# A change to a kernel

A Trainium2 kernel in raw Bass. Each change is traced through the code before it is run; then its result is given, and at the end why.

## The inputs

From the reference program:

~~~python
kernel_name = 'mk_gnn_resnorm_d4_gnn_r16_048ff0'
~~~

The reference program's inputs, by name, type and shape:

~~~text
x: float32 [6250, 256]
src: int32 [106250]
dst: int32 [106250]
edge_weight: float32 [106250]
edge_weight1: float32 [106250, 1]
L0_gnn_weight: float32 [32, 256]
L0_gnn_gamma: float32 [256]
L0_gnn_beta: float32 [256]
L1_gnn_Wq: float32 [256, 256]
L1_gnn_bq: float32 [256]
L1_gnn_Wk: float32 [256, 256]
L1_gnn_bk: float32 [256]
L1_gnn_Wv: float32 [256, 256]
L1_gnn_bv: float32 [256]
L1_gnn_Wo: float32 [256, 256]
L1_gnn_bo: float32 [256]
L2_gnn_W1: float32 [256, 256]
L2_gnn_a1_src: float32 [4, 64]
L2_gnn_a1_dst: float32 [4, 64]
L2_gnn_b1: float32 [256]
L2_gnn_ln_g: float32 [256]
L2_gnn_ln_b: float32 [256]
L2_gnn_W2: float32 [256, 256]
L2_gnn_a2_src: float32 [1, 256]
L2_gnn_a2_dst: float32 [1, 256]
L2_gnn_b2: float32 [256]
L3_gnn_W: float32 [256, 256]
L3_gnn_b: float32 [256]
L3_gnn_gamma: float32 [256]
L3_gnn_beta: float32 [256]
~~~

## The kernel

This version passes the check below. Parts that the changes do not touch are left out, as marked.

~~~python
import concourse.bass as bass
from concourse import mybir
from contextlib import ExitStack
F32 = mybir.dt.float32
I32 = mybir.dt.int32
BF16 = mybir.dt.bfloat16
ALU = mybir.AluOpType
ACT = mybir.ActivationFunctionType
AX = mybir.AxisListType
N, E, D = 6250, 106250, 256
NT = -(-N // 128)
NP = NT * 128
G = 16
NB = -(-((E + 127 * NT) // 128) // G)
TC = -(-NB * G // 128)
# ... lines 16 to 24 stand in the diff
SLOT = [264, 520, 264, 264, 264]
WIDTH = [256, 512, 261, 257, 256]
VALS = [0, 256, 0, 0, 0]
SUMS = [256, 264, 261, 257, 256]
# ... lines 29 to 35 left out
OHS = 16
GRP = 7
XS = 3 * GRP
CHUNK = 4
NCH = -(-NT // CHUNK)
# ... lines 41 to 46 left out
OCT_SIGN = [[1, 1, 1, 1, 1, 1, 1, 1], [1, -1, 1, -1, 1, -1, -1, 1], [1, -1, -1, 1, 1, 1, -1, -1],
            [1, 1, -1, -1, 1, -1, 1, -1], [1, -1, -1, -1, -1, 1, 1, 1], [1, 1, -1, 1, -1, -1, -1, 1],
# ... lines 49 to 55 stand in the diff
    return sum(TS[m] // 4 for m in range(L) if HEADS[m] == 0)
def summed(L):
    return sum(TS[:L])
def past(L):
    return sum(NBS[1:L])
def late(L):
    return sum(NBS[2:L])
def fours(L):
    return sum(TS[1:L]) // 4
# ... lines 65 to 71 stand in the diff
    return NT * sum(m in BY_TILE[name] for m in range(L))
def group_loads(L, g):
    per = lambda m, k: 0 if m == 2 else 1 + (m == 0 and k == NT // GRP - 1)
    done = 16 * sum(per(m, k) for m in range(min(L, 3)) for k in range(g, NT // GRP, 3) if g < 3)
# ... lines 76 to 78 left out
def group_stores(L, g):
    per = lambda m, k: (1, 1, 0)[m]
    return 16 * (sum(per(m, k) for m in range(L) for k in range(g % 3, NT // GRP, 3)) +
                 sum(per(L, k) for k in range(g % 3, g + 1, 3)))
# ... lines 83 to 88 stand in the diff
    if isinstance(value, int) and value <= 0:
        return
    eng.wait_ge(sem, value)
def gate(eng, sem, value):
    wait(eng, sem, value)
    eng.nop(nofuse=True)
def gnn_kernel(nc, a, out):
    ctx = ExitStack()
    with ctx:
        def sb(name, shape, dt=F32):
            return ctx.enter_context(nc.sbuf_tensor(name, shape, dt))
        def sem(name):
            return ctx.enter_context(nc.semaphore(name))
        def dram(name, shape, dt=F32):
            return nc.dram_tensor(name, shape, dt).ap()
        src_p = dram("src_p", (EP,), I32)
        dst_p = dram("dst_p", (EP,), I32)
        ew_p = dram("ew_p", (EP,))
# ... lines 107 to 112 left out
        g1_t = dram("g1_t", (NP, 261))
        g2_t = dram("g2_t", (NP, 257))
        xs_t = dram("xs_t", (NP, D))
# ... lines 116 to 121 stand in the diff
        ring = sb("ring", [128, 64 * 264])
        aux = sb("aux", [128, 4096])
        relx = sb("relx", [128, 1024])
        oht = sb("oht", [128, 2, G * 128], BF16)
        ohc = sb("ohc", [128, OHS, 128])
# ... lines 127 to 132 stand in the diff
        sc = sb("sc", [128, 2, 128])
        fw = sb("fw", [128, 128])
# ... lines 135 to 145 left out
        ident = sb("ident", [128, 128])
        iota = sb("iota", [128, 128])
# ... lines 148 to 150 left out
        half = sb("half", [128, 1])
# ... lines 152 to 155 left out
        cols = sb("cols", [128, 2, 4])
        bn = sb("bn", [128, 2, 4])
        rden = sb("rden", [128, NT, 8])
        dcol = sb("dcol", [128, NT])
        lnst = sb("lnst", [128, 16, 12])
        psum = ctx.enter_context(nc.psum_tensor("bank", [128, 8 * 512], F32))
        banks = [psum[:, 512 * k:512 * k + 512] for k in range(8)]
        agp, qe = banks[0:4], banks[4:6]
        qe4 = [psum[:, 2048:3072], psum[:, 3072:4096]]
        AGP = [8, 3, 4, 4, 8]
# ... lines 166 to 170 left out
        upper = lambda v_: v_.bitcast(BF16)[..., 1::2]
        acc3 = acc[:, :].rearrange("p (n w) -> p n w", w=AW)
# ... lines 173 to 178 stand in the diff
        accb = acc[:, :].bitcast(BF16)
        q_at = lambda n, part: accb[:, 2 * AW * (n + 1) + D * part:2 * AW * (n + 1) + D * part + D]
# ... lines 181 to 189 left out
        def view(*shape, dt=F32):
            size = 1
            for s in shape:
                size *= s
            v = rflat[:, at[0]:at[0] + size]
            at[0] += size
            assert at[0] <= 64 * 264
            if dt is not F32:
                v = v.bitcast(dt)
            if len(shape) == 2:
                v = v.rearrange("p (u v) -> p u v", u=shape[0])
            if len(shape) == 3:
                v = v.rearrange("p (u v w) -> p u v w", u=shape[0], v=shape[1])
            return v
# ... lines 204 to 228 left out
        raw_s = view(TC, 128, dt=I32)
        raw_d = view(TC, 129, dt=I32)
        ewr = view(TC, 128)
        valid = view(TC, 128)
        srcr = view(TC, 128)
        relr = view(TC, 128)
        lt = view(TC, 128)
        fl = view(2, TC)
        sneg = view(T)
# ... lines 238 to 243 stand in the diff
        vrow = sb("vrow", [128, 256])
        wmore = sb("wmore", [128, 7, 256])
# ... lines 246 to 253 left out
        X = view(XS, 256)
# ... lines 255 to 259 left out
        pre = view(2, 256)
        preT = view(2, 256)
        po1 = view(4, 264)
        at[0] = 0
# ... lines 264 to 269 stand in the diff
        s_const = sem("const_ready")
# ... lines 271 to 278 stand in the diff
        s_prep_t = sem("prep_transposed")
        s_mk = sem("masks_made")
        s_mkst = sem("masks_stored")
        s_same = sem("same_loaded")
        shared_sems = {k: sem(k) for k in ("staged", "added", "wready")}
        PASS = []
        for L in range(5):
# ... lines 286 to 311 left out
            NODE.append({"wl": s_wl, **by_tile, **{k: sem(f"n_{k}{P}") for k in names}})
# ... lines 313 to 336 left out
            return tiles_of(L, b) < GS[L]
        def batch_at(L, i, o):
# ... lines 339 to 349 stand in the diff
        @block.sync
        def _(sp):
# ... lines 352 to 354 left out
            C6 = 6 * 128
# ... lines 356 to 366 left out
            row = lambda v: v.rearrange("(o e) -> o e", o=1)
            for dst_v, name in ((dst_p, "dst"), (src_p, "src"), (ew_p, "edge_weight")):
                sp.dma_start(flat(dst_v[0:E]), flat(a[name])).then_inc(s_copy, 16)
            sp.dma_start(row(dst_p[E:EP]), padi[0:1, 1, 0:EP - E]).then_inc(s_copy, 16)
            sp.dma_start(row(src_p[E:EP]), padi[0:1, 0, 0:EP - E]).then_inc(s_copy, 16)
            sp.dma_start(row(ew_p[E:EP]), zrow[0:1, 0:EP - E]).then_inc(s_copy, 16)
# ... lines 373 to 378 stand in the diff
                p, H, G = PASS[L], HEADS[L], GS[L]
                R = G * H
                if L == 0:
                    sp.dma_start(mk1[0:C6, :].rearrange("(c p) w -> p c w", p=128), mkr[:, 0:6, :])\
                        .then_inc(s_mkst, 16)
                    sp.dma_start(mk1[C6:T, :], mkr[0:T - C6, 6, :]).then_inc(s_mkst, 16)
                    sp.dma_start(relb_t[0:C6, :].rearrange("(c p) e -> p c e", p=128), relr_b[:, 0:6, :])\
                        .then_inc(s_mkst, 16)
                    sp.dma_start(relb_t[C6:T, :], relr_b[0:T - C6, 6, :]).then_inc(s_mkst, 16)
# ... lines 388 to 394 stand in the diff
                        line = relb_t[ds(b * G, G), :].rearrange("t e -> (t e)").rearrange("(o w) -> o w", o=1)
                        sp.dma_start(relb[L], line.to_broadcast([128, G * 128])).then_inc(p["rx"], 16)
                    rel_row(0)
                if L == 1:
                    sp.dma_start(same, same_t[:].rearrange("(o e) -> o e", o=1).to_broadcast([128, T])).then_inc(s_same, 16)
                col = lambda v: v.rearrange("(k p) -> p k", p=128)
                bc = lambda v, w, n: v.rearrange("(o w) -> o w", o=1).to_broadcast([n, w])
                def load(dst_v, src_v):
                    sp.dma_start(dst_v, src_v).then_inc(q["wl"], 16)
# ... lines 404 to 470 left out
                group = lambda v, g, m: v[128 * GRP * g:128 * (GRP * g + m), :].rearrange("(t p) w -> p t w", p=128)
                NG = NT // GRP
# ... lines 473 to 483 left out
                def store_group(g):
                    st = q[f"st{g % 3}" if L < 3 else f"st{L - 3}"]
                    sp.wait_ge(q["xn"], through("xn", L) + GRP * g + GRP)
                    sp.nop(nofuse=True)
                    if L == 4 and g == NG - 1:
                        sp.dma_start(group(out, g, GRP - 1), slots(g, GRP - 1)).then_inc(st, 16)
                        sp.dma_start(out[N - last:N, :], X49[0:last, NT - 1, :]).then_inc(st, 16)
                    else:
                        sp.dma_start(group(keep, g, GRP), slots(g, GRP)).then_inc(st, 16)
# ... lines 493 to 499 stand in the diff
                    sp.nop(nofuse=True)
                    load_group(g)
# ... lines 502 to 512 stand in the diff
                    sp.wait_ge(q["po"], through("po", L) + n + 1)
                    sp.nop(nofuse=True)
                    if L == 0:
                        sp.dma_start(kv_t[rws, :], po[:, n % 4, :]).then_inc(ps, 16)
# ... lines 517 to 532 left out
                if L < 3:
                    for r in range(4):
                        sp.wait_ge(q[f"ps{r}"], table_stores(L, NT - 1 - (NT - 1 - r) % 4))
                barrier(sp)
        @block.gpsimd
# ... lines 538 to 546 stand in the diff
            g_.memset(selh[:, :, :], 0.0)
            g_.memset(sel_b[:, :], 0.0)
# ... lines 549 to 561 left out
            ones_where(sel_b[:, :].rearrange("p (h t) -> p h t", h=8)[:, :, 1:], [[-G, 8], [-1, G]])
# ... lines 563 to 571 stand in the diff
            g_.memset(epsc[:, :], EPS)
# ... lines 573 to 578 left out
            fetch(dsel_i[0:64, :], a["dst"], s0_i[0:64, 0:1]).then_inc(s_sel, 16)
            g_.memset(acc[:, :], 0.0)
# ... lines 581 to 587 stand in the diff
            for L in range(5):
                p, W = PASS[L], WIDTH[L]
                g_.tensor_copy(stage[:, 0, :], src_c[:, 0:G]).then_inc(p["staged"], 1)
                def gathers(i, s):
# ... lines 592 to 598 left out
                    for g in range(4):
# ... lines 600 to 603 left out
                        for j in range(4):
                            slot = (s % SETS[L]) * G + 4 * g + j
# ... lines 606 to 617 left out
                if L == 1:
# ... lines 619 to 622 left out
                    weigh_four(NB - 1)
                else:
# ... lines 625 to 631 stand in the diff
                            pool.wait_ge(q[f"ld{n // GRP}"], group_loads(L, n // GRP))
                            pool.wait_ge(q["wl"], loaded(L))
                            pool.nop(nofuse=True)
                        g_.tensor_tensor(X49[:, n, :], X49[:, n, :], vrow[:, :], ALU.add).then_inc(q["xb"], 1)
# ... lines 636 to 673 left out
        def _(act):
            barrier(act)
            for L in range(5):
                p, H, G = PASS[L], HEADS[L], GS[L]
                R = G * H
# ... lines 679 to 691 left out
                if H:
# ... lines 693 to 713 left out
                    def chain(i, o, scores, sums):
# ... lines 715 to 745 left out
                        R = n * H
                        act.activation(first_in[:, par, 0:1], turned[L][par][:, 0:1], ACT.Copy)
                        act.activation(first_in[:, par, 1:2], turned[L][par][:, 0:1], ACT.Identity, scale=-1.0,
                                       bias=onesm[:, 0:1])
# ... lines 750 to 756 left out
                        if L == 3:
                            act.activation(wcol[:, par, 0:n], m0[:, 128:128 + n], ACT.Copy)
                            act.activation(rg[:, rset * G:rset * G + n, 256], m0[:, 128:128 + n], ACT.Identity, scale=0.0,
                                           bias=onesm[:, 0:1])
# ... lines 761 to 763 left out
                        act.activation(corr[:, par, 0:H], m1[:, ONES[L]:ONES[L] + H], ACT.Identity, scale=first_in[:, par, 0:1],
                                       bias=first_in[:, par, 1:2]).then_inc(p["w"], 1)
# ... lines 766 to 799 stand in the diff
                    def bend(c):
                        for k in range(2):
                            ins = act.activation(zT(c, k), zT(c, k), ACT.Tanh if L == 0 else ACT.Relu,
                                                 bias=bn[:, k, 3:4], scale=bn[:, k, 2:3])
# ... lines 804 to 808 left out
                for s in range(NT + 12):
# ... lines 810 to 822 left out
                    if n is not None and L > 2:
                        act.wait_ge(q["nm"], through("nm", L) + n + 1)
                        act.activation(X49[:, n, :], X49[:, n, :], ACT.Identity, scale=lnst[:, n % 16, 10:11],
                                       bias=lnst[:, n % 16, 11:12]).then_inc(q["xn"], 1)
                    n = tiles(s, 7)
                    if n is not None and L == 3:
                        act.wait_ge(q["x3t"], n + 1)
                        wait(act, q["y"], n - 1)
                        act.activation(x3T[:, n % 2, :], banks[n % 2][:, 0:256], ACT.Copy).then_inc(q["x3c"], 1)
# ... lines 832 to 838 stand in the diff
                        act.wait_ge(q["xt"], through("xt", L) + n + 1)
                        wait(act, q["pj"], through("pj", L) + n - 1)
# ... lines 841 to 863 left out
        def _(pe):
            mm = nc.tensor.matmul
            tr = nc.tensor.transpose
# ... lines 867 to 875 left out
            def to_row(bank, vec):
                for c in range(TC):
                    w = min(128, T - 128 * c)
                    ins = mm(banks[bank + c // 4][0:1, 128 * (c % 4):128 * (c % 4) + w], vec[0:w, c:c + 1],
                             ident[0:w, 0:w], start=True, stop=True)
# ... lines 881 to 895 stand in the diff
            pe.wait_ge(s_pd, 7)
            to_row(2, fl[:, 0, :])
            to_row(6, fl[:, 1, :]).then_inc(s_pp, 1)
            barrier(pe)
            for L in range(5):
                p, H, G = PASS[L], HEADS[L], GS[L]
                R, HW = G * H, H * (G + 1)
                pe.sem_inc(p["agg"], 16 * AHEAD[L])
                rg = rings[L]
                vo, width, AB = VALS[L], SUMS[L], AGP[L]
                m0, m1, head, tail, ones_at = M0[L], M1[L], HEAD[L], TAIL[L], ONES[L]
                q = NODE[L]
                if L in (0, 1, 3):
                    pe.wait_ge(q["wl"], loaded(L))
                    for m in range({0: 3, 1: 1, 3: 1}[L]):
                        if m >= 2:
                            pe.wait_ge(q["wc"], m - 1)
                        for kc in range(2):
                            for oc in range(2):
                                ins = tr(banks[2 + m % 2][:, 256 * kc + 128 * oc:256 * kc + 128 * oc + 128],
                                         wraw[L][:, 2 * m + oc, 128 * kc:128 * kc + 128], ident[:, :])
# ... lines 917 to 922 stand in the diff
                        b = i * 4 + rset
                        for k in range(G):
                            slot = rset * G + k
# ... lines 926 to 931 left out
                else:
# ... lines 933 to 997 left out
                    def batch(i, o, scores, sums):
# ... lines 999 to 1003 left out
                        R, HW = n * H, H * (n + 1)
# ... lines 1005 to 1090 left out
                barrier(pe)
                if L == 0:
# ... lines 1093 to 1122 stand in the diff
                        c, j = divmod(n, CHUNK)
# ... lines 1124 to 1130 stand in the diff
                        pe.wait_ge(q["pre"], through("pre", L) + n + 1)
                        wait(pe, q["ptc"], n - 1)
# ... lines 1133 to 1190 left out
        def _(dve):
# ... lines 1192 to 1205 left out
            v.tensor_scalar(cnt[0:64, 0:1], cnt[0:64, 0:1], -1.0, 0.0, ALU.add, ALU.max)
            dve.drain()
# ... lines 1208 to 1213 stand in the diff
            v.tensor_scalar(dsel_f[0:64, :], dsel_f[0:64, :], thr[0:64, 0:1], None, ALU.is_lt)
            dve.drain()
# ... lines 1216 to 1264 left out
            tt(valid[:, :, :], iota[:, :].unsqueeze(1).to_broadcast([128, TC, 128]),
               nv[:, :].unsqueeze(2).to_broadcast([128, TC, 128]), ALU.is_lt)
# ... lines 1267 to 1272 stand in the diff
            tt(srcr[:, :, :], srcr[:, :, :], valid[:, :, :], ALU.mult).then_inc(s_pd, 1)
            def keep_columns(which):
                for c7 in range(TC):
# ... lines 1276 to 1282 stand in the diff
            v.tensor_copy(relr[:, :, :], raw_d[:, :, 0:128])
            v.tensor_scalar(vt[:, :], bt[:, :], -128.0, 1.0, ALU.mult, ALU.add)
# ... lines 1285 to 1302 left out
            v.tensor_scalar(lt[:, :, :], raw_d[:, :, 0:128], float(LOOPS2), LN2, ALU.is_lt, ALU.mult)
            dve.drain()
# ... lines 1305 to 1311 stand in the diff
                v.tensor_copy(lrow[0:1, j, 512:T], banks[3 + 4 * j][0:1, 0:T - 512])
            dve.drain()
# ... lines 1314 to 1324 left out
            offs = [[dve.alloc_register(f"add_at{par}_{k}") for k in range(16)] for par in range(2)]
            for L in range(5):
                p, H, G = PASS[L], HEADS[L], GS[L]
                R, HW = G * H, H * (G + 1)
                width = SUMS[L]
                if L == 0:
                    dve.sem_inc(p["added"], 8)
                rg = rings[L]
# ... lines 1333 to 1335 left out
                if L == 0:
                    dve.wait_ge(q["wl"], loaded(L))
                    for j in range(8):
                        kc, pp = j // 4, 32 * (j % 4)
# ... lines 1340 to 1355 left out
                if L in (1, 2):
                    Hn = HEADS[L + 1]
                    for kc in range(2):
                        for s_, av in ((0, as_b), (1, ad_b)):
                            tt(wtmp, wproj[:, kc, 0:256], av, ALU.mult)
                            dve.drain()
                            v.tensor_reduce(wproj[:, kc, 256 + Hn * s_:256 + Hn * s_ + Hn],
                                            wtmp.rearrange("p (h d) -> p h d", h=Hn), AX.X, ALU.add)
# ... lines 1364 to 1370 stand in the diff
                    win = acc[:, ds(window_at(half, k % 16), width)]
                    dve.wait_ge(p["agg"], b * G + (k + 1 + 16 * AHEAD[L]))
                    dve.wait_ge(p["added"], b * G + (k + 8 + summed(L)))
                    if L == 1:
                        v.scalar_tensor_tensor(win, win, same[:, ds(b * G + k, 1)], agp[k % AGP[L]][:, 0:width],
                                               ALU.mult, ALU.add).then_inc(p["added"], 1)
                    else:
                        tt(win, win, agp[k % AGP[L]][:, 0:width], ALU.add).then_inc(p["added"], 1)
# ... lines 1379 to 1395 stand in the diff
                        hot_four(g)
# ... lines 1397 to 1403 left out
                else:
# ... lines 1405 to 1437 left out
                    def scores_of(b, rset, use, par):
                        n = tiles_of(L, b)
                        R = n * H
# ... lines 1441 to 1504 left out
                    def ch1(b, par, ub):
                        R = tiles_of(L, b) * H
# ... lines 1507 to 1514 left out
                    def ch2(b, par):
                        G_, last = tiles_of(L, b), short(L, b)
                        R, HW = G_ * H, H * (G_ + 1)
# ... lines 1518 to 1539 left out
                    def ch3(b, par):
                        R = tiles_of(L, b) * H
# ... lines 1542 to 1705 left out
                if L in (1, 2, 3):
# ... lines 1707 to 1713 left out
                    if L == 1:
                        tt(rden[:, :, 0:H], rden[:, :, 0:H], dens, ALU.mult)
# ... lines 1716 to 1761 stand in the diff
                    dve.drain()
# ... lines 1763 to 1773 left out
                slot = (lambda n: X[:, n % XS, :]) if L < 3 else (lambda n: X49[:, n, :])
# ... lines 1775 to 1869 left out
~~~

## The check

Each version is built for the chip and then run in the instruction-level simulator with its race detector on. The run must end, and the outputs must be finite and agree with the reference within bounds. A version can fail by a data race, a semaphore race, a deadlock, NaN or inf, wrong values, a read of memory that it has not written, or a refusal by the build. The simulator fills memory that was never written with NaN and refuses most reads of bytes that still belong to an earlier tile.

## Change 1, to the kernel above

~~~diff
--- before.py
+++ after.py
@@ -16,9 +16,12 @@
 T = 128 * TC
 GS = [G, G, 2 * G, 2 * G, G]
 NBS = [-(-NB * G // n) for n in GS]
-TS = 5 * [NB * G]
 ROWS = -(-E // 128)
 EP = (ROWS + 1) * 128
+NBD = -(-ROWS // G)
+TD = NBD * G
+NBT = [NBD, NB, NB, NB, NBD]
+TS = [n * G for n in NBT]
 AW = 264
 SETS = [4, 2, 4, 4, 4]
 AHEAD = [2, 2, 4, 4, 4]
@@ -49,7 +52,7 @@
             [1, 1, 1, -1, -1, 1, -1, -1], [1, -1, 1, 1, -1, -1, 1, -1]]
 ds = bass.ds
 def uses(L, k):
-    return len(range(k // 4, NB, SETS[L]))
+    return len(range(k // 4, NBT[L], SETS[L]))
 def ring_base(L, k):
     return sum(64 * uses(m, k) for m in range(L) if k < 4 * SETS[m])
 def made_before(L):
@@ -65,7 +68,7 @@
 def weighed(L):
     return (0, 0, NB, NB + TS[2] // 4)[L]
 def staged(L):
-    return (NB + 1) * L
+    return sum(NBT[m] + 1 for m in range(L))
 def masks(L, par):
     return sum(16 * (HEADS[m] + 1) * len(range(par, NBS[m], 2)) for m in range(1, L))
 def through(name, L):
@@ -83,6 +86,8 @@
 def table_stores(L, n):
     per = (2, 1, 1, 0, 0)
     return 16 * (sum(per[m] * len(range(n % 4, NT, 4)) for m in range(L)) + per[L] * len(range(n % 4, n + 1, 4)))
+def xs_stores(g):
+    return table_stores(3, NT - 1 - (NT - 1 - g % 2) % 4) + 16 * len(range(g % 2, g + 1, 2))
 def loaded(L):
     return 16 * sum(LOADS[:L + 1])
 def wait(eng, sem, value):
@@ -116,6 +121,9 @@
         relb_t = dram("relb_t", (T, 128), BF16)
         mk1 = dram("mk1", (T, MKW))
         link = dram("link", (T,))
+        src_t = dram("src_t", (128, TD), I32)
+        rel_t = dram("rel_t", (128, TD))
+        twice_t = dram("twice_t", (128, TD))
         same_t = dram("same_t", (T,))
         table = [a["x"], kv_t, g1_t, g2_t, xs_t]
         acc = sb("acc", [128, (NT + 1) * AW])
@@ -127,6 +135,7 @@
         src_c = sb("src_c", [128, T + G], I32)
         rel_c = sb("rel_c", [128, T + G])
         blk_r = sb("blk_r", [1, T], I32)
+        first_r = sb("first_r", [1, T], I32)
         cneg_r = sb("cneg_r", [1, T], BF16)
         stage = sb("stage", [128, 4, G], I32)
         mk = sb("mk", [128, 2, MKW])
@@ -173,6 +182,11 @@
         rflat = ring[:, :]
         rings = [ring[:, 0:16 * SETS[L] * SLOT[L]].rearrange("p (s w) -> p s w", w=SLOT[L]) for L in range(5)]
         ew_c = relx[:, 0:T + G]
+        src_b = oht[:, :, :].rearrange("p u w -> p (u w)")[:, 0:2 * T].bitcast(I32)
+        rel_b = oht[:, :, :].rearrange("p u w -> p (u w)")[:, 2 * T:4 * T].bitcast(F32)
+        twice_c = mk[:, :, :].rearrange("p u w -> p (u w)")[:, 0:TD]
+        twice_r = ohc[:, 0:TC, :]
+        floats = lambda c, n: acc[:, 1024 * c:1024 * c + 2 * n]
         oht1 = aux[:, 0:2048].bitcast(BF16)
         turned = [None] + [[oht[:, 0, :], oht[:, 1, :]]] + 2 * [[oht[:, :, :].rearrange("p u w -> p (u w)"), oht1]]
         relb = [None, relx[:, :].bitcast(BF16)] + 2 * [aux[:, 2048:4096].bitcast(BF16)]
@@ -238,6 +252,12 @@
         lrow = view(2, T)
         zrow = view(256)
         padi = view(2, 256, dt=I32)
+        dense_d = view(TC, 128, dt=I32)
+        dense_s = view(TC, 128, dt=I32)
+        srcd = view(TC, 128)
+        reld = view(TC, 128)
+        next_i = view(TC, dt=I32)
+        firstd = view(TC)
         wout = sb("wout", [128, 2, 256])[:, :, :]
         wproj = sb("wproj", [128, 2, 768])[:, :, :]
         bq3 = sb("bq3", [128, 256], BF16)[:, :]
@@ -264,6 +284,7 @@
         X49 = view(NT, 256)
         x3T = aux[:, 0:512].rearrange("p (u v) -> p u v", u=2)
         aT = aux[:, 0:2048].rearrange("p (u v w) -> p u v w", u=2, v=2)
+        xs_at = ring[:, NT * 256:NT * 256 + 2 * GRP * 256].rearrange("p (n w) -> p n w", w=256)
         stats = aux[:, 2048:2048 + 2 * NCH * 6].rearrange("p (u v) -> p u v", u=2)
         bar = sem("bar")
         s_ring = [sem(f"ring_ready{k}") for k in range(16)]
@@ -271,8 +292,13 @@
         s_first = sem("firsts_loaded")
         s_copy = sem("edges_copied")
         s_xl = sem("last_rows_copied")
+        s_dl = sem("dense_rows_loaded")
+        s_dn = sem("dense_rows_made")
+        s_dt = sem("dense_rows_transposed")
+        s_dc = sem("dense_columns_kept")
+        s_back = sem("dense_columns_back")
         s_sel = sem("rows_selected")
-        s_rows = {k: sem(f"{k}_fetched") for k in ("src", "dst", "ew")}
+        s_rows = {k: sem(f"{k}_fetched") for k in ("src", "dst")}
         s_pd = sem("prep_by_vector")
         s_pp = sem("prep_by_tensor")
         s_prep_c = sem("prep_copied")
@@ -339,11 +365,12 @@
             U = 2
             return i * U + o, o % U, i + o // U, o % 2, i * (U // 2) + o // 2
         def four_batches(eng, L, body):
-            with eng.Fori(0, NB // 4) as i:
+            n = NBT[L]
+            with eng.Fori(0, n // 4) as i:
                 for s in range(4):
                     body(i, s)
-            for s in range(NB % 4):
-                body(NB // 4, s)
+            for s in range(n % 4):
+                body(n // 4, s)
         def tiles(step, skew):
             n = step - skew
             return n if 0 <= n < NT else None
@@ -373,6 +400,20 @@
             last = N - 128 * (NT - 1)
             sp.dma_start(xl[0:last, :], a["x"][N - last:N, :]).then_inc(s_xl, 16)
             sp.dma_start(xl[last:128, :], zrow[0:128 - last, :]).then_inc(s_xl, 16)
+            sp.wait_ge(s_copy, 96)
+            sp.nop(nofuse=True)
+            for rows_v, src_v in ((dense_d, dst_p), (dense_s, src_p), (ewr, ew_p)):
+                sp.dma_start(rows_v[:, 0:6, :], src_v[0:C6 * 128].rearrange("(c p e) -> p c e", p=128, e=128))\
+                    .then_inc(s_dl, 16)
+                sp.dma_start(rows_v[0:TD - C6, 6, :], src_v[C6 * 128:TD * 128].rearrange("(p e) -> p e", e=128))\
+                    .then_inc(s_dl, 16)
+            with nc.allow_non_contiguous_dma("one number of each row"):
+                sp.dma_start(next_i[:, 0:6].unsqueeze(2),
+                             dst_p[128:128 + C6 * 128].rearrange("(c p e) -> p c e", p=128, e=128)[:, :, 0:1])\
+                    .then_inc(s_dl, 16)
+                sp.dma_start(next_i[0:TD - 1 - C6, 6:7],
+                             dst_p[128 + C6 * 128:TD * 128].rearrange("(p e) -> p e", e=128)[:, 0:1])\
+                    .then_inc(s_dl, 16)
             sp.wait_ge(s_xl, 32)
             barrier(sp)
             for L in range(5):
@@ -388,7 +429,9 @@
                     sp.dma_start(link[:].rearrange("(o e) -> o e", o=1),
                                  rows[0:1, :, :].rearrange("o k w -> o (k w)")[:, 0:T]).then_inc(s_mkst, 16)
                     sp.dma_start(same_t[:].rearrange("(o e) -> o e", o=1), same_r).then_inc(s_mkst, 16)
-                    sp.wait_ge(s_mkst, 96)
+                    for dst_v, src_v in ((src_t, src_c[:, 0:TD]), (rel_t, rel_c[:, 0:TD]), (twice_t, twice_c)):
+                        sp.dma_start(dst_v[:, :], src_v).then_inc(s_mkst, 16)
+                    sp.wait_ge(s_mkst, 144)
                 q = NODE[L]
                 if H:
                     def rel_row(b):
@@ -493,7 +536,8 @@
                     if L == 3:
                         sp.wait_ge(q["xs"], GRP * g + GRP)
                         sp.nop(nofuse=True)
-                        sp.dma_start(group(xs_t, g, GRP), acc3[:, GRP * g:GRP * g + GRP, 0:256]).then_inc(st, 16)
+                        sp.dma_start(group(xs_t, g, GRP), xs_at[:, GRP * (g % 2):GRP * (g % 2) + GRP, :])\
+                            .then_inc(q[f"ps{g % 2}"], 16)
                 def reload_group(g):
                     sp.wait_ge(q[f"st{g % 3}"], group_stores(L, g - 3))
                     sp.wait_ge(q["xt"], through("xt", L) + GRP * (g - 2))
@@ -502,11 +546,18 @@
                 if L != 2:
                     for g in range(cycle):
                         load_group(g)
+                if L == 3:
+                    for dst_v, src_v in ((src_c, src_t), (rel_c, rel_t), (ew_c, twice_t)):
+                        sp.dma_start(dst_v[:, 0:TD], src_v[:, :]).then_inc(s_back, 16)
                 if L > 2:
                     for g in range(NG):
                         store_group(g)
                     before = group_stores(1, NG - 1 - (NG - 1 - (L - 3)) % 3)
-                    sp.wait_ge(q[f"st{L - 3}"], before + 16 * (2 * NG if L == 3 else NG + 1))
+                    sp.wait_ge(q[f"st{L - 3}"], before + 16 * (NG if L == 3 else NG + 1))
+                if L == 3:
+                    for r in range(2):
+                        sp.wait_ge(q[f"ps{r}"], xs_stores(NG - 1 - (NG - 1 - r) % 2))
+                    sp.wait_ge(s_back, 48)
                 for n in range(NT if L < 3 else 0):
                     rws = slice(n * 128, n * 128 + 128)
                     ps = q[f"ps{n % 4}"]
@@ -538,9 +589,13 @@
         def _(pool):
             g_ = nc.gpsimd
             g_.memset(first_i[:, :], 100000)
+            g_.memset(next_i[:, :], 100000)
             g_.memset(padi[:, 0, :], 0)
             g_.memset(padi[:, 1, :], 100000)
             g_.memset(zrow[:, :], 0.0)
+            g_.memset(dense_d[:, 6:7, :], 0)
+            g_.memset(dense_s[:, 6:7, :], 0)
+            g_.memset(ewr[:, 6:7, :], 0.0)
             pool.drain()
             pool.sem_inc(s_const, 1)
             g_.memset(ident[:, :], 0.0)
@@ -563,9 +618,9 @@
             ones_where(sel_w[:, :].rearrange("p (h t) -> p h t", h=4)[:, :, 1:], [[-2 * G, 4], [-1, 2 * G]])
             pool.drain()
             pool.sem_inc(s_const, 1)
-            g_.memset(src_c[:, T:T + G], 0)
-            g_.memset(rel_c[:, T:T + G], 0.0)
-            g_.memset(ew_c[:, T:T + G], 0.0)
+            g_.memset(src_c[:, TD:T + G], 0)
+            g_.memset(rel_c[:, TD:T + G], 0.0)
+            g_.memset(ew_c[:, TD:T + G], 0.0)
             g_.memset(ones[:, :], 1.0)
             g_.memset(ones_b[:, :], 1.0)
             g_.memset(half[:, :], -0.5)
@@ -581,7 +636,7 @@
             pool.wait_ge(s_copy, 96)
             pool.wait_ge(s_pd, 4)
             pool.nop(nofuse=True)
-            for name, dst_v, src_v in (("src", raw_s, src_p), ("dst", raw_d, dst_p), ("ew", ewr, ew_p)):
+            for name, dst_v, src_v in (("src", raw_s, src_p), ("dst", raw_d, dst_p)):
                 for c in range(TC):
                     fetch(dst_v[:, c, :], src_v, s_i[:, c:c + 1]).then_inc(s_rows[name], 16)
             barrier(pool)
@@ -625,7 +680,15 @@
                     four_batches(pool, L, gathers)
                 barrier(pool)
                 q = NODE[L]
+                if L == 0:
+                    g_.tensor_copy(src_c[:, 0:T], src_b)
+                    g_.tensor_copy(rel_c[:, 0:T], rel_b)
                 for s in range(NT + 9):
+                    n = tiles(s, 4)
+                    if n is not None and L == 3:
+                        pool.wait_ge(q["pre"], through("pre", L) + n + 1)
+                        pool.nop(nofuse=True)
+                        g_.memset(acc3[:, n, :], 0.0)
                     n = tiles(s, 0)
                     if n is not None and L == 3:
                         if n % GRP == 0:
@@ -766,34 +829,18 @@
                     softmax_batches(act, L, chain)
                 barrier(act)
                 if L in (0, 4):
-                    zT = lambda c, oc: acc[:, c * CHUNK * AW + oc * wide(c):c * CHUNK * AW + (oc + 1) * wide(c)]
                     wide = lambda c: 128 * min(CHUNK, NT - c * CHUNK)
+                    zT = lambda c, oc: floats(c, wide(c))[:, oc * wide(c):(oc + 1) * wide(c)]
                     if L == 4:
                         act.wait_ge(q["wl"], loaded(L))
-                    def scale_half(c):
-                        for n in range(c * CHUNK + CHUNK // 2, min(c * CHUNK + CHUNK, NT)):
-                            ins = act.activation(acc3[:, n, 0:256], acc3[:, n, 0:256], ACT.Copy, scale=dcol[:, n:n + 1])
-                        ins.then_inc(q["sa"], 1)
-                    if L == 4:
-                        scale_half(0)
-                    for s in range(NCH if L == 4 else 0):
-                        if (s + 1) * CHUNK + CHUNK // 2 < NT:
-                            scale_half(s + 1)
-                        act.wait_ge(q["ta"], s + 1)
-                        act.activation(zT(s, 0), banks[2 * (s % 2)][:, 0:wide(s)], ACT.Identity, bias=cols[:, 0, 2:3])\
-                            .then_inc(q["tac"], 1)
-                    for s in range(NCH + 1 if L == 0 else 0):
-                        if s < NCH:
-                            c, w = s, wide(s)
-                            act.wait_ge(q["ta"], c + 1)
-                            wait(act, q["z"], c - 1)
-                            act.activation(aT[:, c % 2, 0, 0:w], banks[2 * (c % 2)][:, 0:w], ACT.Copy)\
-                                .then_inc(q["tac"], 1)
-                        if s >= 1:
-                            c, w = s - 1, wide(s - 1)
-                            act.wait_ge(q["z"], c + 1)
-                            zb = banks[4 + 2 * (c % 2)][:, 0:w]
-                            act.activation(zT(c, 0), zb, ACT.Copy).then_inc(q["zc"], 1)
+                    for c in range(NCH if L == 4 else 0):
+                        act.wait_ge(q["tav"], c + 1)
+                        for k in range(2):
+                            ins = act.activation(zT(c, k), aT[:, c % 2, k, 0:wide(c)], ACT.Identity, bias=cols[:, k, 2:3])
+                        ins.then_inc(q["tac"], 1)
+                    for c in range(NCH if L == 0 else 0):
+                        act.wait_ge(q["z"], c + 1)
+                        act.activation(zT(c, 0), banks[4 + 2 * (c % 2)][:, 0:wide(c)], ACT.Copy).then_inc(q["zc"], 1)
                     act.wait_ge(s_sq, {0: 1, 4: 3}[L])
                     act.activation(bn[:, :, 1], bn[:, :, 1], ACT.Sqrt).then_inc(s_sqd, 1)
                     act.wait_ge(q["w"], 2 if L == 0 else 1)
@@ -832,7 +879,9 @@
                     n = tiles(s, 8)
                     if n is not None and L == 3:
                         act.wait_ge(q["y"], n + 1)
-                        act.activation(acc3[:, n, 0:256], banks[2 + n % 2][:, 0:256], ACT.Copy, scale=dcol[:, n:n + 1])\
+                        if n % GRP == 0 and n >= 2 * GRP:
+                            act.wait_ge(q[f"ps{n // GRP % 2}"], xs_stores(n // GRP - 2))
+                        act.activation(xs_at[:, n % (2 * GRP), :], banks[2 + n % 2][:, 0:256], ACT.Copy, scale=dcol[:, n:n + 1])\
                             .then_inc(q["xs"], 1)
                     n = tiles(s, 7 if L == 1 else 6)
                     if n is not None and L < 3:
@@ -881,15 +930,23 @@
                 return ins
             pe.wait_ge(s_pd, 4)
             to_row(0, bt).then_inc(s_pp, 1)
+            pe.wait_ge(s_dn, 1)
+            to_row(2, firstd).then_inc(s_dt, 1)
+            for c in range(4 * TC):
+                which, c7 = divmod(c, TC)
+                n = 128 if c7 < TC - 1 else TD - 128 * (TC - 1)
+                rows_v = (srcd, reld, ewr, twice_r)[which]
+                if c >= 2:
+                    pe.wait_ge(s_dc, c)
+                tr(banks[4 + c % 2][:, 0:n], rows_v[0:n, c7, :], ident[0:n, 0:n]).then_inc(s_dt, 1)
+            pe.wait_ge(s_dc, 4 * TC + 1)
             pe.wait_ge(s_pd, 5)
-            for c in range(3 * TC):
+            for c in range(2 * TC):
                 which, c7 = divmod(c, TC)
                 n = 128 if c7 < TC - 1 else T - 128 * (TC - 1)
-                rows_v = (srcr, relr, ewr)[which]
+                rows_v = (srcr, relr)[which]
                 if c7 == 0 and which == 1:
                     pe.wait_ge(s_pd, 6)
-                if c7 == 0 and which == 2:
-                    pe.wait_ge(s_rows["ew"], 16 * TC)
                 if c >= 2:
                     pe.wait_ge(s_prep_c, c - 1)
                 tr(banks[4 + c % 2][:, 0:n], rows_v[0:n, c7, :], ident[0:n, 0:n]).then_inc(s_prep_t, 1)
@@ -917,6 +974,11 @@
                         ins.then_inc(q["wt"], 1)
                     pe.wait_ge(q["wc"], {0: 3, 1: 1, 3: 1}[L])
                 def window_sum(slot, hot, k):
+                    if not H:
+                        for h in range(2):
+                            ins = mm(banks[k % AB][:, 128 * h:128 * h + 128], rg[:, slot, 128 * h:128 * h + 128],
+                                     ohc[:, hot, :], start=True, stop=True)
+                        return ins
                     return mm(banks[k % AB][:, 0:width], ohc[:, hot, :], rg[:, slot, vo:vo + width], start=True, stop=True)
                 if not H:
                     def add_batch(i, rset):
@@ -1093,30 +1155,23 @@
                     pe.wait_ge(q["w"], 1)
                 if L in (0, 4):
                     wide = lambda c: 128 * min(CHUNK, NT - c * CHUNK)
-                    for s in range(NCH + 1 if L == 0 else NCH):
-                        if s < NCH:
-                            c = s
-                            wait(pe, q["tac"], c - 1)
-                            wait(pe, q["tav"], c - 1)
-                            if L == 4:
-                                pe.wait_ge(q["sc"], c + 1)
-                                pe.wait_ge(q["sa"], min(c + 1, len(range(CHUNK // 2, NT, CHUNK))))
+                    for c in range(NCH if L == 4 else 0):
+                        wait(pe, q["tav"], c - 1)
+                        for j in range(wide(c) // 128):
+                            n = c * CHUNK + j
+                            ins = mm(banks[c % 2][:, 128 * j:128 * j + 128], dcol[:, n:n + 1].to_broadcast([128, 128]),
+                                     ident[:, :], start=True, stop=True)
+                        ins.then_inc(q["ta"], 1)
+                    for c in range(NCH if L == 0 else 0):
+                        w = wide(c)
+                        zin = floats(c, w).rearrange("p (n k) -> p k n", k=2)
+                        wait(pe, q["zc"], c - 1)
+                        wait(pe, q["zv"], c - 1)
+                        for oc in range(2):
                             for kc in range(2):
-                                for j in range(wide(c) // 128):
-                                    ins = tr(banks[2 * (c % 2) + kc][:, 128 * j:128 * j + 128],
-                                             acc3[:, c * CHUNK + j, 128 * kc:128 * kc + 128], ident[:, :])
-                            ins.then_inc(q["ta"], 1)
-                        if s >= 1 and L == 0:
-                            c, w = s - 1, wide(s - 1)
-                            pe.wait_ge(q["tac"], c + 1)
-                            pe.wait_ge(q["tav"], c + 1)
-                            wait(pe, q["zc"], c - 1)
-                            wait(pe, q["zv"], c - 1)
-                            for oc in range(2):
-                                for kc in range(2):
-                                    ins = mm(banks[4 + 2 * (c % 2) + oc][:, 0:w], wout[:, kc, 128 * oc:128 * oc + 128],
-                                             aT[:, c % 2, kc, 0:w], start=kc == 0, stop=kc == 1)
-                            ins.then_inc(q["z"], 1)
+                                ins = mm(banks[4 + 2 * (c % 2) + oc][:, 0:w], wout[:, kc, 128 * oc:128 * oc + 128],
+                                         zin[:, kc, :], start=kc == 0, stop=kc == 1)
+                        ins.then_inc(q["z"], 1)
                 for s in range(NT + 12):
                     n = tiles(s, 0)
                     if n is not None and L in (0, 4):
@@ -1124,7 +1179,7 @@
                         pe.wait_ge(q["th"], c + 1)
                         wait(pe, q["rr"], through("rr", L) + n - 1)
                         for oc in range(2):
-                            o = c * CHUNK * AW + oc * wide(c) + 128 * j
+                            o = 1024 * c + oc * wide(c) + 128 * j
                             ins = tr(banks[n % 2][:, 128 * oc:128 * oc + 128], acc[:, o:o + 128], ident[:, :])
                         ins.then_inc(q["bt"], 1)
                     if n is not None and L == 1:
@@ -1208,6 +1263,16 @@
             v.tensor_scalar(cnt[0:64, 1:2], cnt[0:64, 0:1], 128.0, float(E - 128), ALU.mult, ALU.min)
             dve.drain()
             v.tensor_copy(s0_i[0:64, :], cnt[0:64, 1:2]).then_inc(s_pd, 1)
+            dve.wait_ge(s_dl, 128)
+            v.tensor_copy(srcd[:, :, :], dense_s[:, :, :])
+            v.tensor_copy(reld[:, :, :], dense_d[:, :, :])
+            v.tensor_scalar(firstd[:, :], dense_d[:, :, 0], float(N - 1), None, ALU.min)
+            tt(twice_r[:, :, 0:127], dense_d[:, :, 0:127], dense_d[:, :, 1:128], ALU.not_equal)
+            tt(twice_r[:, :, 127], dense_d[:, :, 127], next_i[:, :], ALU.not_equal)
+            dve.drain()
+            v.tensor_scalar(twice_r[:, :, :], twice_r[:, :, :], 1.0, None, ALU.add)
+            tt(reld[:, :, :], reld[:, :, :], firstd[:, :].unsqueeze(2).to_broadcast([128, TC, 128]), ALU.subtract)\
+                .then_inc(s_dn, 1)
             dve.wait_ge(s_sel, 16)
             v.tensor_copy(dsel_f[0:64, :], dsel_i[0:64, :])
             dve.drain()
@@ -1267,6 +1332,15 @@
             dve.wait_ge(s_pp, 3)
             v.tensor_copy(blk_r[0:1, 0:512], banks[0][0:1, 0:512])
             v.tensor_copy(blk_r[0:1, 512:T], banks[1][0:1, 0:T - 512])
+            dve.wait_ge(s_dt, 1)
+            v.tensor_copy(first_r[0:1, 0:512], banks[2][0:1, 0:512])
+            v.tensor_copy(first_r[0:1, 512:T], banks[3][0:1, 0:T - 512]).then_inc(s_dc, 1)
+            for c in range(4 * TC):
+                which, c7 = divmod(c, TC)
+                n = 128 if c7 < TC - 1 else TD - 128 * (TC - 1)
+                dve.wait_ge(s_dt, c + 2)
+                v.tensor_copy((src_c, rel_c, ew_c, twice_c)[which][:, 128 * c7:128 * c7 + n], banks[4 + c % 2][:, 0:n])\
+                    .then_inc(s_dc, 1)
             dve.wait_ge(s_rows["src"], 16 * TC)
             v.tensor_copy(srcr[:, :, :], raw_s[:, :, :])
             dve.drain()
@@ -1276,7 +1350,7 @@
                     c = which * TC + c7
                     n = 128 if c7 < TC - 1 else T - 128 * (TC - 1)
                     dve.wait_ge(s_prep_t, c + 1)
-                    v.tensor_copy((src_c, rel_c, ew_c)[which][:, 128 * c7:128 * c7 + n], banks[4 + c % 2][:, 0:n])\
+                    v.tensor_copy((src_b, rel_b)[which][:, 128 * c7:128 * c7 + n], banks[4 + c % 2][:, 0:n])\
                         .then_inc(s_prep_c, 1)
             keep_columns(0)
             dve.wait_ge(s_rows["dst"], 16 * TC)
@@ -1305,7 +1379,6 @@
             tt(mkr[:, :, 385:513], mkr[:, :, 385:513], lt[:, :, :], ALU.mult)
             v.tensor_scalar(mkr[:, :, 1:128], mkr[:, :, 1:128], -BIG, None, ALU.mult)
             v.tensor_scalar(mkr[:, :, 129:385], mkr[:, :, 129:385], -BIG, None, ALU.mult)
-            keep_columns(2)
             dve.wait_ge(s_pp, 4)
             for j in range(2):
                 v.tensor_copy(lrow[0:1, j, 0:512], banks[2 + 4 * j][0:1, 0:512])
@@ -1364,7 +1437,7 @@
                             dve.drain()
                     dve.sem_inc(q["w"], 1)
                 def load_offsets(b, half, k):
-                    dve.load(offs[half], blk_r[0:1, ds(b * G + k, 16)])
+                    dve.load(offs[half], (blk_r if H else first_r)[0:1, ds(b * G + k, 16)])
                 def window_at(half, k):
                     return dve.snap(offs[half][k], min_val=0, max_val=NT - 1) * AW
                 def add_window(b, half, k):
@@ -1379,17 +1452,16 @@
                 if not H:
                     def hot_four(g):
                         for k in range(4 * g, 4 * g + 4):
-                            if L == 0:
-                                ins = v.tensor_scalar(ohc[:, k % OHS, :], iota[:, :], rel_c[:, k:k + 1], ew_c[:, k:k + 1],
-                                                      ALU.is_equal, ALU.mult)
-                            else:
-                                ins = v.tensor_scalar(ohc[:, k % OHS, :], iota[:, :], rel_c[:, k:k + 1], None, ALU.is_equal)
+                            ins = v.tensor_scalar(ohc[:, k % OHS, :], iota[:, :], rel_c[:, k:k + 1], ew_c[:, k:k + 1],
+                                                  ALU.is_equal, ALU.mult)
                         ins.then_inc(p["wready"], 1)
                     def add_four(g):
                         for k in range(4 * g, 4 * g + 4):
                             dve.wait_ge(p["added"], k + 8 + summed(L))
-                            win = acc[:, ds(window_at(k // G % 2, k % G), width)]
-                            tt(win, win, banks[k % 8][:, 0:width], ALU.add).then_inc(p["added"], 1)
+                            at_ = dve.snap(offs[k // G % 2][k % G], min_val=0, max_val=N - 1) * 2
+                            win = acc[:, ds(at_, 256)].rearrange("p (n h) -> p n h", h=2)
+                            tt(win, win, banks[k % 8][:, 0:256].rearrange("p (h n) -> p n h", h=2), ALU.add)\
+                                .then_inc(p["added"], 1)
                     quads = TS[L] // 4
                     load_offsets(0, 0, 0)
                     for g in range(LEAD):
@@ -1716,46 +1788,29 @@
                         dve.drain()
                 if L in (0, 4):
                     wide = lambda c: 128 * min(CHUNK, NT - c * CHUNK)
-                    zT = lambda c, oc: acc[:, c * CHUNK * AW + oc * wide(c):c * CHUNK * AW + (oc + 1) * wide(c)]
-                    if L == 4:
-                        dve.wait_ge(q["wl"], loaded(L))
-                    def scale_chunk(c):
-                        for n in range(c * CHUNK, min(c * CHUNK + CHUNK // 2, NT)):
-                            ins = v.tensor_scalar(acc3[:, n, 0:256], acc3[:, n, 0:256], dcol[:, n:n + 1], None, ALU.mult)
-                        ins.then_inc(q["sc"], 1)
-                    if L == 4:
-                        scale_chunk(0)
-                    for s in range(NCH + 1 if L == 4 else 0):
-                        if s + 1 < NCH:
-                            scale_chunk(s + 1)
-                        if s >= 1:
-                            c = s - 1
-                            valid_n = min(wide(c), N - c * CHUNK * 128)
-                            dve.wait_ge(q["tac"], c + 1)
-                            for k in range(2):
-                                v.bn_stats(stats[:, k, 6 * c:6 * c + 6], zT(c, k)[:, 0:valid_n])
-                        if s < NCH:
-                            dve.wait_ge(q["ta"], s + 1)
-                            v.tensor_scalar(zT(s, 1), banks[2 * (s % 2) + 1][:, 0:wide(s)], cols[:, 1, 2:3], None,
-                                            ALU.add).then_inc(q["tav"], 1)
-                        dve.drain()
-                    for s in range(NCH + 2 if L == 0 else 0):
+                    zT = lambda c, oc: floats(c, wide(c))[:, oc * wide(c):(oc + 1) * wide(c)]
+                    def stats_of(c, done):
+                        valid_n = min(wide(c), N - c * CHUNK * 128)
+                        dve.wait_ge(q[done], c + 1)
+                        for k in range(2):
+                            v.bn_stats(stats[:, k, 6 * c:6 * c + 6], zT(c, k)[:, 0:valid_n])
+                    for s in range(NCH + 2 if L == 4 else 0):
                         if s < NCH:
                             c, w = s, wide(s)
                             dve.wait_ge(q["ta"], c + 1)
-                            wait(dve, q["z"], c - 1)
-                            v.tensor_copy(aT[:, c % 2, 1, 0:w], banks[2 * (c % 2) + 1][:, 0:w]).then_inc(q["tav"], 1)
-                        if 1 <= s <= NCH:
-                            c, w = s - 1, wide(s - 1)
+                            wait(dve, q["tac"], c - 1)
+                            tt(aT[:, c % 2, :, 0:w], floats(c, w).rearrange("p (n k) -> p k n", k=2),
+                               banks[c % 2][:, 0:w].unsqueeze(1).to_broadcast([128, 2, w]), ALU.mult).then_inc(q["tav"], 1)
+                        if s >= 2:
+                            stats_of(s - 2, "tac")
+                        dve.drain()
+                    for s in range(NCH + 1 if L == 0 else 0):
+                        if s < NCH:
+                            c, w = s, wide(s)
                             dve.wait_ge(q["z"], c + 1)
-                            zb = banks[4 + 2 * (c % 2) + 1][:, 0:w]
-                            v.tensor_copy(zT(c, 1), zb).then_inc(q["zv"], 1)
-                        if s >= 2:
-                            c = s - 2
-                            valid_n = min(wide(c), N - c * CHUNK * 128)
-                            dve.wait_ge(q["zc"], c + 1)
-                            for k in range(2):
-                                v.bn_stats(stats[:, k, 6 * c:6 * c + 6], zT(c, k)[:, 0:valid_n])
+                            v.tensor_copy(zT(c, 1), banks[4 + 2 * (c % 2) + 1][:, 0:w]).then_inc(q["zv"], 1)
+                        if s >= 1:
+                            stats_of(s - 1, "zc")
                         dve.drain()
                     for k in range(2):
                         v.bn_aggr(bn[:, k, 0:2], stats[:, k, :])
~~~

### Trace

1. Inventory in diff order.
- Constants: NBD, TD, NBT and a per-layer TS. `uses` and `staged` follow NBT. `xs_stores` is new.
- Memory: DRAM `src_t`, `rel_t`, `twice_t`; SBUF `first_r`; aliases `src_b`/`rel_b` in oht, `twice_c` in mk, `twice_r` in ohc, `floats` in acc, `xs_at` in ring; six prep views.
- Semaphores: s_dl, s_dn, s_dt, s_dc, s_back are added; s_rows["ew"] goes.
- SP: dense loads, three column saves and their reload, xs stores moved to ps0/ps1.
- Pool: memsets, copy-back of bucket columns, acc clearing in L 3.
- ACT, PE, DVE: dense prep columns, transposed window sums for L 0 and 4, shorter chunk pipelines.

2. Sizes. 112473/128 gives 879, so NB = 55 and T = 896. ROWS = 831, EP = 106496, NBD = 52, TD = 832, TS = [832, 880, 880, 880, 832]. C6 = 768, so the tail has 64 rows: `src_v[C6*128:TD*128]` is 98304..106496, exactly EP. The tail of `next_i` is 98432..106496, 63 rows, matching `0:TD-1-C6`. In bounds.

3. Are the dense rows initialised? Pool memsets plane 6 of `dense_d`, `dense_s` and `ewr`, and all of `next_i`, before its first drain and `sem_inc(s_const, 1)`. SP's `zrow`/`padi` DMAs need the same increment; its wait is in left-out lines. SP then makes 3*2+2 = 8 loads, and `dve.wait_ge(s_dl, 128)` asks for all 128 increments. Partitions 64 and up of plane 6 read as 0, 0, 0.0 and 100000. No NaN source here.

4. Does the prep handshake close? PE `to_row(2, firstd)` gives s_dt = 1; transpose c gives c+2, and DVE waits c+2. DVE gives s_dc = 1 after `first_r`, then c+2 after copy c. PE at c=2 waits 2, the copy of c=0 out of bank 4. At c=27 it waits 27, the copy of c=25 out of bank 5. The end wait 4*7+1 = 29 equals the total. Banks 2/3 and 4/5 are therefore free for the later `to_row(2, fl...)` and the bucket transposes. s_dn comes from DVE before its wait on s_pp 3, and PE's third s_pp is issued before it waits on s_dn. No cycle in the printed lines.

5. DVE values. `firstd` is drained before the subtract and `twice_r` before the in-place add. The last edge of each destination gets 2, the others 1. Row 830's next value is padding. An all-padding row has first 6249 and rel 93751, which matches no iota entry. Layer 4 formerly kept xs in acc as an extra self term. The doubled last edge replaces it if that edge is the self loop. The existing LN2 factor at mkr columns 385:513 suggests the same convention, but the input order is left out. A 128-edge row must also span at most 128 nodes; with a self loop on every node it does.

6. Windows. For layers without heads, the matmul takes features as stationary and the one-hot as moving, so the output is [feature, node] in columns 128h..128h+127. DVE adds through `"p (n h) -> p n h"` at 2*first. The highest column is 12498+256 = 12754, under 13200. Two `start=True` groups share a bank but neither accumulates: the Trainium skill's PSUM page says only bits are cleared, not data. `add_four` still waits `k + 8 + summed(L)`, so overlapping windows serialise, and one tensor input comes from PSUM.

7. Layer 0 chunks. PE reads `floats(c, w)` stride 2 for all four matmuls, then increments z. ACT and DVE overwrite that range only after `z >= c+1`. Banks 4..7: at c=2 PE waits zc and zv at 1. Statistics of s-1 follow a drain and zc. The last chunk has width 128 and 106 valid columns.

8. Does the tighter z layout collide with q storage? z now starts at 1024c while `q_at(n)` writes float columns 264(n+1)..+255. At n=43 that is 11616..11871, chunk 11 offset 352..607, touching tile 47, which is n+4. The old layout reached n+3. PE transposes z for tile s at skew 0, while ACT handles the later x transpose at skew 6, so the projection for n is issued after tile n+6 was transposed, and MATMULs complete in order. The margin shrank but remains.

9. Layer 4 chunks. Broadcast dcol against identity puts dcol[j] in every row of bank c%2. At c=2 PE waits tav 1 and DVE waits tac 1 for the aT half. ACT writes zT(c) after tav, so DVE has finished reading it. Two waits went with the removed blocks. DVE's `wait_ge(q["wl"], ...)` is covered: every tac comes after ACT's own wl wait, and DVE waits tac through 13. The sc/sa waits went with their increments.

10. Columns across layers. Saves: six earlier increments plus three give 144 for s_mkst, waited before SP proceeds to the edge barrier. Bucket columns sit in oht, which layer 0 does not use in printed code, and Pool copies them back in its node phase after the edge barrier. T..T+G stays zero. In layer 3 SP reloads 0:832 and waits s_back 48 before its barrier. The layer-4 look-ahead stage reads columns 832..847, valid old bucket indices, unused. `ew_c` in relx is free after layer 1.

11. xs staging. xs_at covers ring columns 12544..16127, below 16896 and after X49. ps0 base: `table_stores(3, 48)`; ps1 base: `table_stores(3, 45)`, residues 0 and 1. ACT at n=14 waits for group 0's store, and SP can issue that after xn 7 and xs 7. Final waits name groups 6 and 5. st0 now counts 7 rather than 14, matching one store per group. Is some layer-3 view beyond 12544? Left out.

12. Clearing acc. Pool waits `pre` for tile n, then memsets `acc3[:, n, :]`; 49 tiles cover 12936 columns, above 12754. Skew 4 fits NT+9 steps, and tile n's xb add was issued four steps earlier, so Pool does not block itself. The DVE line incrementing pre in layer 3 is left out.

13. Space. Printed prep views, including new 3598, come to about 13347 of 16896 words; mkr's home is left out. `first_r` adds 3584 bytes; the total cannot be formed. Other loops over layer 0/4 batches use `TS[L]`, `NBT[L]`; 832 is a multiple of 16, so `four_batches` has no remainder.

14. Weighing. No fault follows from the printed lines. The riskiest access is Pool's memset of acc during layer 3, closed by `pool.wait_ge(q["pre"], through("pre", L) + n + 1)`, with the z/q overlap next, closed by PE order. Residual risk lies in the left-out DVE loop, view placement and the self-loop convention. The forecast is a pass.

Verdict before the run: it passes the check (chance of passing: 76 in 100).

### Result

The version passed the check. It also gave the right result on a Trainium2 chip.

## Why change 1 passed

A near version failed with a data race:

~~~text
PsumBankConflict: PSUM bank conflict (core 0): PE WRITE(bank) and the earlier DVE READ(bank) both use PSUM bank 4, partitions 0-31, and nothing orders them: the earlier instruction is DVE instruction #50 and engine PE is only synchronized with DVE instructions through #49.
Prior Instruction I-22084 : DVE TensorCopy wait:S[dense_rows_transposed]>=2 out=[dt.int32@src_c_set:[[912, 128], [1, 128]]] in=[dt.float32@bank_set+2048:[[4096, 128], [1, 128]]]  update:S[dense_columns_kept]++1
[cut]
~~~

From that version to this one:

~~~diff
--- before.py
+++ after.py
@@ -938,5 +938,5 @@
                 rows_v = (srcd, reld, ewr, twice_r)[which]
                 if c >= 2:
-                    pe.wait_ge(s_dc, c - 1)
+                    pe.wait_ge(s_dc, c)
                 tr(banks[4 + c % 2][:, 0:n], rows_v[0:n, c7, :], ident[0:n, 0:n]).then_inc(s_dt, 1)
             pe.wait_ge(s_dc, 4 * TC + 1)
~~~

The easiest place to break is the dense-row handshake over banks 4 and 5. PE writes transpose `c` into `banks[4 + c % 2]`, so copy `c - 2` must have left that bank. On DVE the `first_r` copy already adds 1 to `s_dc`, so copy `c` brings it to `c + 2`, and copy `c - 2` is finished at exactly `c`. PE asks for that: `pe.wait_ge(s_dc, c)`.

The near version waited for `c - 1`. At `c = 2` that is 1, which the `first_r` copy alone supplies. The message matches: DVE #50 waits for `dense_rows_transposed` >= 2, reads the bank tensor at +2048 (bank 4) and writes `src_c`. That is copy 0, while PE is synchronized only through #49, likely the second `first_r` copy.

The bucket loop may keep `pe.wait_ge(s_prep_c, c - 1)`, because nothing printed adds to `s_prep_c` before its copy 0.

The rule is in the message: two engines may not use one PSUM bank on the same partitions unordered. The Trainium skill's PSUM page agrees and says the chip raises `PSUM_COLLISION` rather than stalling. The near version on a chip: not run.

The trace in hindsight. The forecast was right. Step 4 decided it: it counted the extra `first_r` increment and checked `c = 2` and `c = 27`; `c = 2` is the case the near run trips on.

False: step 2, "112473/128 gives 879"; the code floors to 878, and `NB` is 55 all the same. Step 9, "Two waits went with the removed blocks": more went, since the step itself names wl, sc and sa, and PE's layer 4 wait on `tac` went too. Step 13, "832 is a multiple of 16, so `four_batches` has no remainder": the reason does not hold, since 880 is a multiple of 16 too and its 55 batches leave 3; there is no remainder because `NBD` = 52 is a multiple of 4.

Steps 5, 8, 10, 11 and 12 rested partly on left-out lines: input order, q writes, use of oht, layer 3 views and the `pre` increment. The pass shows no detected fault there under these inputs. Step 14 ranked other accesses as riskier than the handshake.

To carry over. When a semaphore that guards alternating PSUM banks also counts an earlier copy, recompute each reuse threshold with that offset; `c - 1` copied from a loop without the offset lets PE write one copy too early.
